# A change to a kernel

A Trainium2 kernel in raw Bass. Each change is traced through the code before it is run; then its result is given, and at the end why.

## The inputs

The reference program's inputs, by name, type and shape:

~~~text
L0_attn_inputs: float32 [16, 256, 128]
L0_attn_Wq: float32 [128, 32]
L0_attn_Wk: float32 [128, 32]
L0_attn_Wvdown: float32 [128, 32]
L0_attn_Wvup: float32 [32, 128]
L0_ffn_w_gate: int32 [384, 128]
L0_ffn_w_up: int32 [384, 128]
L0_ffn_w_down: int32 [128, 384]
L1_attn_Wq: float32 [4, 128, 128]
L1_attn_Wk: float32 [4, 128, 128]
L1_attn_Wv: float32 [4, 128, 128]
L1_attn_Wo: float32 [4, 128, 128]
L1_attn_bo: float32 [4, 128]
L1_attn_ln1_g: float32 [4, 128]
L1_attn_ln1_b: float32 [4, 128]
L1_attn_W1: float32 [4, 128, 512]
L1_attn_b1: float32 [4, 512]
L1_attn_W2: float32 [4, 512, 128]
L1_attn_b2: float32 [4, 128]
L1_attn_ln2_g: float32 [4, 128]
L1_attn_ln2_b: float32 [4, 128]
L1_ffn_phi: float32 [128, 64, 32]
L1_ffn_W: float32 [64, 128, 128]
L1_ffn_b: float32 [64, 128]
L2_attn_Wq: float32 [128, 128]
L2_attn_Wk: float32 [128, 128]
L2_attn_Wv: float32 [128, 128]
L2_attn_Wo: float32 [128, 128]
L2_ffn_w1: float32 [128, 512]
L2_ffn_b1: float32 [512]
L2_ffn_w2: float32 [512, 128]
L2_ffn_b2: float32 [128]
L3_attn_in_proj_w: float32 [128, 512]
L3_attn_conv_w: float32 [256, 4]
L3_attn_conv_b: float32 [256]
L3_attn_B_proj_w: float32 [128, 1024]
L3_attn_C_proj_w: float32 [128, 1024]
L3_attn_dt_bias: float32 [16]
L3_attn_A_log: float32 [16]
L3_attn_D_param: float32 [16]
L3_attn_out_proj_w: float32 [256, 128]
L3_attn_resid_mix_m: float32 [2, 128]
L3_attn_mamba_scale: float32 [128]
L3_attn_m_fc_w: float32 [128, 512]
L3_attn_m_proj_w: float32 [512, 128]
L3_attn_m_mlp_scale: float32 [128]
L3_attn_resid_mix_a: float32 [2, 128]
L3_attn_q_w: float32 [128, 128]
L3_attn_k_w: float32 [128, 32]
L3_attn_v_w: float32 [128, 32]
L3_attn_o_w: float32 [128, 128]
L3_attn_q_gain: float32 [16]
L3_attn_attn_scale: float32 [128]
L3_attn_a_fc_w: float32 [128, 512]
L3_attn_a_proj_w: float32 [512, 128]
L3_attn_a_mlp_scale: float32 [128]
L3_ffn_gate_w: float32 [128, 8]
L3_ffn_w1: float32 [8, 128, 512]
L3_ffn_w2: float32 [8, 512, 128]
~~~

## The kernel

This version passes the check below. Parts that the changes do not touch are left out, as marked.

~~~python
from contextlib import ExitStack
import numpy as np
import concourse.bass as bass
from concourse import mybir
F32 = mybir.dt.float32
BF16 = mybir.dt.bfloat16
I32 = mybir.dt.int32
ALU = mybir.AluOpType
ACT = mybir.ActivationFunctionType
X_AX = mybir.AxisListType.X
NEG = -3.0e38
FMIN = float(np.finfo(np.float32).min)
EPS = float(np.finfo(np.float32).eps)
# ... lines 14 to 20 stand in the diff
        at[name] = (off, n)
        off += n
    return at, off
WA, NA = layout([("wq0", 32), ("wk0", 32), ("wvd", 128), ("wvu", 128)]
# ... lines 25 to 31 stand in the diff
                 ("qkv", 192), ("ow", 128)])
# ... lines 33 to 39 stand in the diff
                  ("mq", 2), ("mqs", 2), ("mk", 4), ("mks", 4), ("one", 4), ("at2", 2), ("one16", 1), ("at16", 4),
                  ("bm64", 32), ("bm16", 64), ("iota", 128), ("mrow", 112), ("mcol", 16), ("mrowT", 112), ("mcolT", 16)])
LAST = "last"
class Signal:
    def __init__(self, sem, table):
# ... lines 45 to 47 left out
    def inc(self, key=LAST):
        self.n += 1
        if key != LAST:
            assert self.strict or key not in self.at, key
            self.at[key] = self.n
        return self.sem, 1
# ... lines 54 to 63 left out
    def wait_ge(self, sig, key=LAST):
        v = sig.val(key)
        if self.met.get(id(sig), 0) < v:
            self.met[id(sig)] = v
            self.e.wait_ge(sig.sem, v)
    def wait_dma(self, sem, v=16):
        if self.met.get(id(sem), 0) < v:
            self.met[id(sem)] = v
            self.e.wait_ge(sem, v)
# ... lines 73 to 79 left out
class Lane:
    def __init__(self, n, mem, ps, rs, x, signals, banks=None, first=0):
        self.n, self.M, self.ps, self.r, self.x = n, mem, ps, rs, x
        self.P, self.A, self.D, self.G = signals
# ... lines 84 to 86 left out
    def bank(self, pe, i, sig, key):
        self.banks.fill(pe, self.first + i, sig, key)
        return self.ps[i]
# ... lines 90 to 103 left out
def v4(ps):
    return ps[:, :].rearrange("p (t c) -> p t c", c=128)
def rep4(v):
    return v.unsqueeze(1).to_broadcast([128, 4, 128])
def build(nc, tables, wa, wb, wc, wd, wm, wi, ve, co, step, xin, out):
    ctx = ExitStack()
    with ctx:
        def sb(name, shape, dt=F32):
            return ctx.enter_context(nc.sbuf_tensor(name, shape, dt))
        XA = sb("XA", [128, 32, 128])
        LN = sb("LN", [128, LANES * LW])
        wAB = sb("wAB", [128, 8192])
# ... lines 116 to 118 left out
        MISC = sb("MISC", [128, 228])
# ... lines 120 to 122 left out
        PS = ctx.enter_context(nc.psum_tensor("ps", [128, 4096], F32))
        psum = [PS[:, 512 * i:512 * i + 512] for i in range(8)]
        def sem(name):
            return ctx.enter_context(nc.semaphore(name))
        def signals(name):
            return [Signal(sem(f"{name}{n}"), tables.setdefault(f"{name}{n}", {})) for n in range(LANES + 1)]
        PD, AD, DD, GD = signals("pe_done"), signals("act_done"), signals("dve_done"), signals("pool_done")
        got_co, got_wa0, got_wa, got_step, got_ve = (sem(f"got_{n}") for n in ("co", "wa0", "wa", "step", "ve"))
        got_wi, got_phi, got_wc, got_wm, stored = (sem(f"got_{n}") for n in ("wi", "phi", "wc", "wm", "out"))
        got_x = [sem(f"got_x{n}") for n in range(8)]
        got_w = [sem(f"got_w{n}") for n in range(4)]
        got_we = [sem(f"got_we{n}") for n in range(8)]
        def wv(name):
            for tab, t, base in ((WA, wAB, 0), (WM, wAB, 4096), (WC, wCs, 0), (VE, vecs, 0), (CO, cons, 0)):
                if name in tab:
                    o, n = tab[name]
                    return t[:, base + o:base + o + n]
            raise KeyError(name)
        def w3(name):
            return wv(name).rearrange("p (j c) -> p j c", c=128)
        ident = wv("ident")
# ... lines 144 to 161 left out
        def dve_norm(dve, c, k, src, dst, rms=False, eps=1e-5):
# ... lines 163 to 180 left out
            dve.wait_ge(c.G, (k, "rstd"))
            for i in range(4):
                rs = r[:, 40 + i:41 + i]
# ... lines 184 to 189 left out
        def pool_norm(pool, c, k):
            pool.wait_ge(DD[LANES], "mhalf")
            pool.wait_ge(c.D, (k, "var"))
            pool.e.tensor_tensor(c.r[:, 40:44], c.r[:, 36:40], mhalf, ALU.pow).then_inc(*c.G.inc((k, "rstd")))
            yield
        def dve_post(dve, c, k, X, Y):
            yield from dve_norm(dve, c, k, Y, Y)
            dve.wait_ge(c.D)
            dve.e.tensor_tensor(X, X, Y, ALU.add).then_inc(*c.D.inc((k, "x")))
# ... lines 199 to 205 left out
        def act_copy(act, c, k, dst, ps, fill, done):
            act.wait_ge(c.P, named(k, fill))
            act.e.copy(dst, ps).then_inc(*c.A.inc(named(k, done)))
        def dve_copy(dve, c, k, dst, ps, fill, done):
            dve.wait_ge(c.P, named(k, fill))
            dve.e.tensor_copy(dst, ps).then_inc(*c.D.inc(named(k, done)))
# ... lines 212 to 241 left out
        def idle(n):
            for _ in range(n):
                yield
# ... lines 245 to 339 left out
        def pe_values(pe, quads, window):
            po = spare(6)
# ... lines 342 to 348 left out
        def dve_attend(dve, k, quads, nb, nw):
# ... lines 350 to 359 left out
            for t in range(-nb - 1, n + 4):
# ... lines 361 to 385 left out
                if w is not None:
# ... lines 387 to 390 left out
                    dve.e.reciprocal(RL, sums[:, :, :, qs[0].l:qs[-1].l + 1:max(1, qs[-1].l - qs[0].l)]).then_inc(*D4.inc())
# ... lines 392 to 397 left out
        def act_attend(act, k, quads, nb, nw):
            n = len(quads)
            for t in range(n + 4):
                w, on = window_at(t, nw, quads), done_at(t - 3, nb, nw, quads)
                if t < n:
                    act.wait_ge(P4, (k, t, "first"))
                    act.e.activation(PT[t % 4][:, 0:2, :], pair(4), ACT.Exp).then_inc(*A4.inc())
# ... lines 405 to 418 left out
        def views01(c):
            M = c.M
# ... lines 421 to 739 left out
        def act_l0(act, c, g):
# ... lines 741 to 750 left out
            for b in range(2):
                for qt in range(2):
# ... lines 753 to 755 left out
                    act.e.activation(sc, sc, ACT.Exp, bias=st[:, 3 * qt:3 * qt + 1],
                                     accum_out=st[:, 3 * qt + 1:3 * qt + 2]).then_inc(*c.A.inc((k, t, "exp")))
# ... lines 758 to 891 left out
        def views23(c):
            M = c.M
# ... lines 894 to 1010 left out
        def pe_scan(pe, c, k, b, v, kn, km):
# ... lines 1012 to 1075 left out
            for hh in range(2):
                pe.wait_ge(c.G, (k, hh, "gated"))
# ... lines 1078 to 1085 left out
        def dve_scan(dve, c, k, b, v, kn):
            VT, Z = v["VT"], v["Z"]
            dve.wait_ge(DD[LANES], "drev")
            dve.wait_ge(c.G, (k[0], "scan", "zeros"))
            for j in range(2):
                dve.wait_ge(c.P, (k, j, "vt"))
                vt = c.ps[j][:, 0:256]
                if j == 0:
                    dve.e.tensor_tensor(v["xr"].rearrange("p (h d) -> p h d", d=16), vt.rearrange("p (h d) -> p h d", d=16),
                                        DREV.unsqueeze(2).to_broadcast([128, 16, 16]), ALU.mult).then_inc(
# ... lines 1096 to 1100 left out
            for hh in range(2):
                kh = (k, hh)
                yt = v["yt"][hh]
                yield
                yield
                for j in range(2):
                    for odd in range(2):
                        n0 = 8 * odd + 4 * hh
                        dve.wait_ge(DD[LANES], ("lm", n0 + 3))
# ... lines 1110 to 1116 left out
                    else:
                        dve.wait_ge(AD[LANES], "dout")
                        dve.wait_ge(c.P, (kh, "off_pe"))
                        if hh:
                            dve.wait_ge(c.G, (k, 0, "sum"))
# ... lines 1122 to 1124 left out
                    dve.e.scalar_tensor_tensor(yt[:, j * 128:(j + 1) * 128], VT[:, hh, gl], wv("dpar")[:, hh:hh + 1],
                                               c.ps[0][:, 0:128], ALU.mult, ALU.add).then_inc(*c.D.inc((kh, j, "y")))
                    yield
                    if j == 0:
                        dve.wait_ge(c.P, (kh, "hs_pe"))
                        dve.e.tensor_tensor(v["HS"], c.ps[1][:, 0:128].rearrange("p (j c) -> p j c", j=4),
                                            wv("bm64").unsqueeze(1).to_broadcast([128, 4, 32]), ALU.mult).then_inc(
# ... lines 1132 to 1135 left out
            dve.e.tensor_tensor(tmp, c.ps[0][:, 0:256].rearrange("p (t c) -> p t c", t=2),
                                wv("msc").unsqueeze(1).to_broadcast([128, 2, 128]), ALU.mult).then_inc(*c.D.inc((k, "out")))
            dve.wait_ge(c.D)
            dve.e.tensor_tensor(Z[:, 2 * b:2 * b + 2, :], Z[:, 2 * b:2 * b + 2, :], tmp, ALU.add).then_inc(*c.D.inc())
            yield
        def act_scan(act, c, k, v):
            yield
            for hh in range(2):
# ... lines 1144 to 1152 left out
                act.e.copy(v["BB"], c.ps[1][:, :]).then_inc(*c.A.inc((kh, "bT")))
# ... lines 1154 to 1158 left out
        def pool_scan(pool, c, k, b, v, kn):
            yield
            for hh in range(2):
                kh, yt = (k, hh), v["yt"][hh]
# ... lines 1163 to 1165 left out
                pool.e.tensor_tensor(yt[:, 128:256], yt[:, 128:256], v["off"], ALU.add).then_inc(*c.G.inc((k, hh, "sum")))
                pool.wait_ge(c.G, (k, hh, "sum"))
                pool.e.tensor_tensor(yt, yt, v["GT"][:, hh, 256 * b:256 * b + 256], ALU.mult).then_inc(
# ... lines 1169 to 1171 left out
        def mixed(dve, c, k, dst, a_, ra, b_, rb, tmp):
            dve.e.tensor_tensor(v4(tmp), b_, rep4(rb), ALU.mult).then_inc(*c.D.inc())
            dve.e.tensor_tensor(dst, a_, rep4(ra), ALU.mult).then_inc(*c.D.inc())
            dve.wait_ge(c.D)
            dve.e.tensor_tensor(dst, dst, v4(tmp), ALU.add).then_inc(*c.D.inc((k, "mixed")))
        def scaled(dve, c, k, fill, done, Z, rep, tmp):
            dve.wait_ge(c.P, (k, fill))
            dve.e.tensor_tensor(v4(tmp), v4(c.ps[0]), rep4(rep), ALU.mult).then_inc(*c.D.inc((k, done)))
            dve.wait_ge(c.D)
            dve.e.tensor_tensor(Z, Z, v4(tmp), ALU.add).then_inc(*c.D.inc())
# ... lines 1182 to 1205 left out
        def act_keys(act, c, k, v, name, fill):
            act.wait_ge(c.P, (k, fill))
            for r in range(4):
                ins = act.e.activation(v["KA"][r], c.ps[1][:, :], ACT.Identity, scale=wv(name)[:, r:r + 1],
                                       bias=wv("one")[:, r:r + 1])
# ... lines 1211 to 1219 left out
        def dve_mid(dve, c, g):
# ... lines 1221 to 1230 left out
            dve.wait_dma(got_ve)
            dve.wait_ge(c.P, (k, "sum"))
            dve.e.tensor_tensor(O4, v4(c.ps[0]), rep4(wv("l2b2")), ALU.add).then_inc(*c.D.inc((k, "y")))
# ... lines 1234 to 1241 left out
            for n in range(2):
# ... lines 1243 to 1246 left out
                dve.e.tensor_scalar(v["VT"][:, n, :], v["RAW"][:, n, :], w4[:, 3:4], wv("convb")[:, n:n + 1], ALU.mult,
                                    ALU.add).then_inc(*c.D.inc())
# ... lines 1249 to 1264 left out
            for t in range(4):
# ... lines 1266 to 1269 left out
                dve.e.tensor_reduce(rb[:, 20 * t:20 * t + 20], b_.rearrange("p (h d) -> p h d", d=8), X_AX,
                                    ALU.add).then_inc(*c.D.inc())
            dve.wait_ge(c.D)
            dve.e.tensor_scalar(rb, rb, 0.125, EPS, ALU.mult, ALU.add).then_inc(*c.D.inc((k, "ms")))
            yield
            dve.wait_ge(c.A, (k, "rms"))
            dve.e.reciprocal(rb, rb).then_inc(*c.D.inc())
            r4 = rb.rearrange("p (t c) -> p t c", c=20)
            dve.wait_ge(c.D)
            dve.e.scalar_tensor_tensor(r4[:, :, 0:16], r4[:, :, 0:16], float(np.float32(8.0 ** -0.5)),
                                       wv("qg").unsqueeze(1).to_broadcast([128, 4, 16]), ALU.mult, ALU.mult).then_inc(
# ... lines 1281 to 1283 left out
            dve.e.tensor_tensor(qk, qk, rb.unsqueeze(2).to_broadcast([128, 80, 8]), ALU.mult).then_inc(*c.D.inc())
            for t in range(4):
# ... lines 1286 to 1299 left out
                dve.e.tensor_tensor(xb, r3[:, :, 4:8], u3[:, :, 4:8], ALU.subtract).then_inc(*c.D.inc())
# ... lines 1301 to 1303 left out
                dve.e.tensor_copy(kr4, k3_.unsqueeze(2).to_broadcast([128, 4, 4, 8])).then_inc(
# ... lines 1305 to 1314 left out
        def act_l2_in(act, c, g):
# ... lines 1316 to 1322 left out
            act.wait_ge(c.G, (k, "zeros"))
            act_copy(act, c, k, heads_of(v, 0, 4), c.ps[0][:, :].rearrange("p (x r d) -> p x r d", r=4, d=8), "vp_pe", "vp")
            yield
        def act_mid(act, c, g):
# ... lines 1327 to 1343 left out
            for n in range(2):
                act.wait_ge(c.P, (k, "val", n))
                act.e.copy(v["RAW"][:, n, :], c.ps[n][:, :]).then_inc(*c.A.inc((k, "raw", n)))
# ... lines 1347 to 1361 left out
            for g2 in range(2):
                p3 = c.ps[g2][:, 0:384].rearrange("p (t c) -> p t c", c=192)
                act.wait_ge(c.G, (k, "zeros"))
# ... lines 1365 to 1382 left out
        def pool_values(pool, c, k, v):
            pool.e.memset(v["VH"], 0.0).then_inc(*c.G.inc())
            x = v["VH"][:, :, 8:9]
            pool.wait_ge(c.G)
# ... lines 1387 to 1393 left out
        def pool_mid(pool, c, g):
# ... lines 1395 to 1402 left out
            pool.e.memset(v["XV"], 0.0).then_inc(*c.G.inc((g, "scan", "zeros")))
# ... lines 1404 to 1412 left out
        def pool_l3_out(pool, c, g):
            yield from pool_norm(pool, c, (g, "am"))
            yield from idle(3)
            yield from pool_norm(pool, c, (g, "l3p"))
            yield
        XTA, YA = LN[:, 0:4096], LN[:, 8192:12288].rearrange("p (b m e) -> p b m e", b=16, m=2)
        ZX = LN[:, 4096:8192].rearrange("p (t c) -> p t c", c=128)
        XN4 = ZX.rearrange("p (b m) d -> p b m d", m=2)
        phi = wAB[:, 0:2048]
        MR = MISC[:, 4:36].rearrange("p (m b) -> p m b", m=2)
        LS = MISC[:, 36:68].rearrange("p (m b) -> p m b", m=2)
        def chains(banks=None):
# ... lines 1425 to 1439 stand in the diff
            pe_tr4(pe, c, k, zx[:, 4 * g:4 * g + 4, :], 0, c.A)
            yield
        def act_in(act, c, k, g, zx, xta):
            yield
            act_copy(act, c, k, xta[:, 512 * g:512 * g + 512], c.ps[0][:, :], "tr", "xT")
            yield
        def dve_in(dve, c, k, g, zx, xta):
            yield from dve_norm(dve, c, k, XG[g], zx[:, 4 * g:4 * g + 4, :])
            yield
# ... lines 1449 to 1474 stand in the diff
                                          views2(c, mt)["D3"][:, 4 * g + i, :], start=mt == 0, stop=mt == 1)
# ... lines 1476 to 1635 stand in the diff
            for i in range(4):
                t = 4 * g + i
                dve.e.tensor_scalar(YG[:, i, :], YG[:, i, :], LS[:, t % 2, t // 2:t // 2 + 1], None, ALU.mult).then_inc(
                    *c.D.inc())
            yield from dve_post(dve, c, (g, "so"), XG[g], YG)
        def pool_out(pool, c, g):
            yield from pool_norm(pool, c, (g, "so"))
        YS = LN[:, 0:8192].rearrange("p (e q d) -> p e q d", e=8, q=8)
        WE = [LN[:, 8192 + 1024 * e:9216 + 1024 * e] for e in range(8)]
# ... lines 1645 to 1656 left out
        def pe_route(pe):
            D, P = DD[LANES], PD[LANES]
            pe.wait_dma(got_ve)
# ... lines 1660 to 1679 left out
        def act_route(act):
            act.wait_ge(DD[LANES], "gap")
            act.e.activation(PRB, PRB, ACT.Exp).then_inc(*AD[LANES].inc("pexp"))
        def dve_route(dve):
# ... lines 1684 to 1688 left out
            dve.e.tensor_reduce(st4[:, 0:32], p3, X_AX, ALU.max).then_inc(*D.inc())
            dve.wait_ge(D)
            dve.e.tensor_tensor(s3, p3, st4[:, 0:32].unsqueeze(2).to_broadcast([128, 32, 8]), ALU.subtract).then_inc(
                *D.inc("gap"))
            dve.wait_ge(AD[LANES], "pexp")
            dve.e.tensor_reduce(st4[:, 32:64], s3, X_AX, ALU.add).then_inc(*D.inc())
            dve.wait_ge(D)
            dve.e.reciprocal(st4[:, 32:64], st4[:, 32:64]).then_inc(*D.inc())
# ... lines 1697 to 1744 left out
        def pe_put(pe, c):
            n = c.n
            o4 = HB[n].rearrange("p (e m t) -> p e m t", e=8, m=2)
            for q in (n, n + 4):
# ... lines 1749 to 1758 left out
                for it in range(16):
                    pe.wait_ge(DD[it % 4], (("ex", it), "y"))
# ... lines 1761 to 1802 left out
        def dve_take(dve, c):
            n = c.n
            oh = [HB[n][:, 0:512], HB[n][:, 512:1024]]
            dve.wait_ge(DD[LANES], "RK")
# ... lines 1807 to 1824 left out
        def dve_put(dve, c):
            n, r = c.n, c.r
            for q in (n, n + 4):
                k = ("put", q)
                og = [LN[:, 30720 + 512 * n:31232 + 512 * n], LN[:, 16384 + 512 * q:16896 + 512 * q]]
                for m in range(2):
                    for eh in range(2):
# ... lines 1832 to 1835 left out
                        else:
                            for b in range(16):
                                dve.wait_ge(PD[b % 4], (("take", b), "taken", 1))
# ... lines 1839 to 1865 left out
                dve.e.tensor_scalar(sb_[:, 8:12], sb_[:, 4:8], EPSB, None, ALU.add).then_inc(*c.D.inc((k, "evar")))
# ... lines 1867 to 1873 left out
                dve.e.reciprocal(r[:, 40:44], sb_[:, 12:16]).then_inc(*c.D.inc())
# ... lines 1875 to 1879 left out
                dve.e.tensor_tensor(XG[q], XG[q], YB, ALU.add).then_inc(*c.D.inc((k, "out")))
# ... lines 1881 to 1884 left out
        def run_lanes(make, eng, lag, ls=None):
            together([chain(make, eng, c, (c.n, c.n + 4)) for c in ls or lanes()], lag)
        def run_in(make, eng, ph, zx, xta, ls=None):
# ... lines 1888 to 1910 left out
        def pe_program(e):
# ... lines 1912 to 1940 left out
            pe.wait_ge(DD[LANES], "RK")
            ls = lanes(Banks())
            for make in (pe_take, pe_expert, pe_put):
                together([make(pe, c) for c in ls], 1)
        def act_program(e):
            act = Engine(e)
            act.wait_dma(got_co)
            act.wait_ge(PD[LANES], "wv_pe")
            act.e.copy(WV, psum[0][:, 0:128]).then_inc(*AD[LANES].inc("wv"))
# ... lines 1950 to 1967 left out
            ls = lanes()
            for make in (act_take, act_expert, act_put):
                together([make(act, c) for c in ls], 1)
        def dve_program(e):
            dve = Engine(e)
            dve.e.memset(mhalf, -0.5).then_inc(*DD[LANES].inc("mhalf"))
            dve.wait_dma(got_wi)
            dve.e.tensor_scalar(WGU, WI_S, float(np.float32(1.0 / 127.0)), None, ALU.mult).then_inc(
                *DD[LANES].inc("wgu"))
            def attend(ka, quads, nb, nw):
                dve_attend(dve, ka, quads, nb, nw)
            phase1(dve, lanes(), dve_l0, dve_l1_in, dve_l1_out, attend)
            ended(DD, "p1")
            sync_all(dve, "p1")
            run_in(dve_in, dve, "in2", ZX, XTA)
            ended(DD, "p2in")
# ... lines 1984 to 1990 stand in the diff
            run_lanes(dve_out, dve, 1)
            ended(DD, "p2")
            sync_all(dve, "p2")
            phase3(dve, lanes(), dve_l2_in, dve_mid, dve_l3_out, attend)
            ended(DD, "p3")
            sync_all(dve, "p3")
            run_in(dve_in, dve, "in4", ZX4, XTA4)
            ended(DD, "p4in")
            sync_all(dve, "p4in")
            dve_route(dve)
            ls = lanes()
            for make in (dve_take, dve_expert, dve_put):
                together([make(dve, c) for c in ls], 1)
        def pool_program(e):
# ... lines 2005 to 2017 left out
            ended(GD, "p3")
            sync_all(pool, "p3")
            run_in(pool_in, pool, "in4", ZX4, XTA4)
            ended(GD, "p4in")
        def sp_program(e):
            sp = Engine(e)
            xrows = xin.rearrange("b (t p) d -> p (b t) d", p=128)
            def load_x(g):
                e.dma_start(XA[:, 4 * g:4 * g + 4, :], xrows[:, 4 * g:4 * g + 4, :]).then_inc(got_x[g], 16)
# ... lines 2027 to 2032 stand in the diff
            e.dma_start(wAB[:, 0:320], wa[:, 0:320]).then_inc(got_wa0, 16)
            e.dma_start(WI_S, wi).then_inc(got_wi, 16)
            load_x(2)
            load_x(3)
            e.dma_start(STEPM, step).then_inc(got_step, 16)
            e.dma_start(vecs[:, :], ve).then_inc(got_ve, 16)
            e.dma_start(wAB[:, 320:NA], wa[:, 320:NA]).then_inc(got_wa, 16)
            for g in range(4, 8):
                load_x(g)
            sync_all(sp, "p1")
            e.dma_start(phi, wb[:, 0:2048]).then_inc(got_phi, 16)
            for q in range(4):
# ... lines 2045 to 2051 stand in the diff
            sync_all(sp, "p3")
            for x in range(8):
                e.dma_start(WE[x], wd[:, 1024 * x:1024 * (x + 1)]).then_inc(got_we[x], 16)
            for q in range(8):
                sp.wait_ge(DD[q % 4], (("put", q), "out"))
                e.dma_start(orows[:, 4 * q:4 * q + 4, :], XG[q]).then_inc(stored, 16)
            sp.wait_dma(stored, 16 * 8)
# ... lines 2059 to 2115 left out
def kernel(**inputs):
# ... lines 2117 to 2120 left out
    I = {k: _np.asarray(v) for k, v in inputs.items()}
# ... lines 2122 to 2134 left out
    def heads(v):
        return _np.concatenate([rep(v), _np.repeat(v, 16).reshape(2, 128).T], axis=1)
    def spread(w):
        a = _np.zeros((128, 4, 32), _np.float32)
        a[:, :, 0:16] = w[:, 0:64].reshape(128, 4, 16)
        return a.reshape(128, 128)
    pa = {"wq0": I["L0_attn_Wq"], "wk0": I["L0_attn_Wk"], "wvd": I["L0_attn_Wvdown"].T, "wvu": I["L0_attn_Wvup"]}
    for i in range(4):
        q, k, v = I["L1_attn_Wq"][i], I["L1_attn_Wk"][i], I["L1_attn_Wv"][i]
        pa[f"l1q{i}"], pa[f"l1k{i}"] = spread(q), spread(k)
        pa[f"l1vqk{i}"] = _np.concatenate([v, q[:, 64:], k[:, 64:]], axis=1)
        o = I["L1_attn_Wo"][i].reshape(2, 4, 16, 128)
# ... lines 2147 to 2153 stand in the diff
          "bp": I["L3_attn_B_proj_w"], "cp": I["L3_attn_C_proj_w"], "outp": ktiles(I["L3_attn_out_proj_w"]),
          "qkv": _np.concatenate([I["L3_attn_q_w"], I["L3_attn_k_w"], I["L3_attn_v_w"]], axis=1),
          "ow": I["L3_attn_o_w"]}
    pd = {}
    for e in range(8):
        pd[f"w1{e}"], pd[f"w2{e}"] = I["L3_ffn_w1"][e], ktiles(I["L3_ffn_w2"][e])
    pm = {"mfc": I["L3_attn_m_fc_w"], "mpj": ktiles(I["L3_attn_m_proj_w"]),
          "afc": I["L3_attn_a_fc_w"], "apj": ktiles(I["L3_attn_a_proj_w"])}
    pi = {"wg": I["L0_ffn_w_gate"].T, "wu": I["L0_ffn_w_up"].T, "wd": ktiles(I["L0_ffn_w_down"].T)}
    pv = {"ln1g": I["L1_attn_ln1_g"].T, "ln1b": I["L1_attn_ln1_b"].T, "ln2g": I["L1_attn_ln2_g"].T,
          "ln2b": I["L1_attn_ln2_b"].T,
          "b1": I["L1_attn_b1"].reshape(4, 4, 128).transpose(2, 0, 1).reshape(128, 16),
          "l2b1": I["L2_ffn_b1"].reshape(4, 128).T,
# ... lines 2167 to 2173 stand in the diff
          "ra1": rep(I["L3_attn_resid_mix_a"][1]), "asc": rep(I["L3_attn_attn_scale"]),
          "amsc": rep(I["L3_attn_a_mlp_scale"])}
    arrays = {
        "wa": pack(WA, NA, pa), "wb": pack(WB, NB, pb), "wc": pack(WC, NC, pc), "wd": pack(WD, ND, pd), "wm": pack(WM, NM, pm),
        "wi": pack(WI, NI, pi, _np.int32), "ve": pack(VE, NV, pv), "co": shape_constants(), "step": step_constant(),
        "xin": _np.ascontiguousarray(I["L0_attn_inputs"]),
# ... lines 2180 to 2189 left out
~~~

## The check

Each version is built for the chip and then run in the instruction-level simulator with its race detector on. The run must end, and the outputs must be finite and agree with the reference within bounds. A version can fail by a data race, a semaphore race, a deadlock, NaN or inf, wrong values, a read of memory that it has not written, or a refusal by the build. The simulator fills memory that was never written with NaN and refuses most reads of bytes that still belong to an earlier tile. The race detector takes semaphore waits and drains, with what follows from them, as order. Queue order serves between TensorE's matmuls and transposes, except in the row-tile case below; on another engine it does not order a compute instruction's write after an earlier compute instruction's read, whatever the distance. It also counts as data races, when nothing orders them, two engines on one PSUM bank and 32-partition quadrant, reads included; two matmuls from different row tiles of one tiling mode into one bank and quadrant; and two Pool instructions in which different Q7 cores both read or both write the same 16 partitions, the cores being counted from each operand's start partition. A wait on an engine's compute instruction covers its earlier compute instructions. Most reads of SBUF or PSUM bytes last written under another tensor's name are refused, padding included.

## Change 1, to the kernel above

~~~diff
--- before.py
+++ after.py
@@ -14,7 +14,7 @@
 EPSB = 1.0013580322265625e-05
 LANES = 4
 LW = 8192
-LAG1, LAG2, LAG3 = 1, 9, 1
+LAG1, LAG2, LAG3 = 1, 7, 1
 def layout(pieces):
     at, off = {}, 0
     for name, n in pieces:
@@ -25,7 +25,7 @@
                 + [(f"{n}{i}", w) for i in range(4)
                    for n, w in (("l1q", 128), ("l1k", 128), ("l1vqk", 256), ("l1o", 128), ("l1w1", 512), ("l1w2", 512))]
                 + [("bo", 512), ("b2", 512)])
-WB, NB = layout([("phi", 2048), ("W", 8192)])
+WB, NB = layout([("phi", 2048), ("W", 8192), ("b", 2048)])
 WM, NM = layout([("mfc", 512), ("mpj", 512), ("afc", 512), ("apj", 512)])
 WC, NC = layout([("l2q", 128), ("l2k", 128), ("l2v", 128), ("l2o", 128), ("l2w1", 512), ("l2w2", 512),
                  ("inp", 512), ("bp", 1024), ("cp", 1024), ("outp", 256),
@@ -33,7 +33,7 @@
 WD, ND = layout([(f"{n}{e}", 512) for e in range(8) for n in ("w1", "w2")])
 WI, NI = layout([("wg", 384), ("wu", 384), ("wd", 384)])
 VE, NV = layout([("ln1g", 4), ("ln1b", 4), ("ln2g", 4), ("ln2b", 4), ("b1", 16), ("l2b1", 4), ("convw", 8),
-                 ("convb", 2), ("dpar", 2), ("mb", 64), ("dt", 18), ("al", 18),
+                 ("convb", 2), ("dpar", 2), ("dt", 18), ("al", 18),
                  ("qg", 16), ("gate", 8), ("l2b2", 128), ("rm0", 128), ("rm1", 128),
                  ("msc", 128), ("mmsc", 128), ("ra0", 128), ("ra1", 128), ("asc", 128), ("amsc", 128)])
 CO, NCO = layout([("ident", 128), ("dif", 128), ("tri", 128), ("rev", 1), ("cos", 8), ("sin", 8),
@@ -1425,15 +1425,18 @@
             return [Lane(n, LN[:, 12288 + 8192 * n:20480 + 8192 * n], psum[4 * n:4 * n + 4], RS[:, 2 * n:2 * n + 2, :],
                          M1[:, 128 * n:128 * n + 128], (PD[n], AD[n], DD[n], GD[n]), banks, 4 * n) for n in range(2)]
         def views2(c, mt):
-            L, D = c.M[:, 2048 * mt:2048 * mt + 2048], c.M[:, 4096 + 2048 * mt:6144 + 2048 * mt]
-            return {"L3": L.rearrange("p (b s) -> p b s", b=16), "Ls": L.rearrange("p (b s) -> p s b", b=16),
+            E, D = c.M[:, 2048 * mt:2048 * mt + 2048], c.M[:, 4096 + 2048 * mt:6144 + 2048 * mt]
+            SL = LN[:, 28672 + 2048 * c.n:30720 + 2048 * c.n]
+            return {"E3": E.rearrange("p (b s) -> p b s", b=16),
                     "D": D, "D3": D.rearrange("p (b s) -> p b s", b=16), "Ds": D.rearrange("p (b s) -> p s b", b=16),
-                    "SL": LN[:, 28672 + 2048 * c.n:30720 + 2048 * c.n].rearrange("p (b s) -> p b s", b=16),
-                    "yt": c.M[:, 4096:6144].rearrange("p (b s) -> p b s", b=16),
-                    "ym": c.M[:, 6144:8192].rearrange("p (b e) -> p b e", b=16),
-                    "eT": [wAB[:, 4096 + 1024 * c.n + 512 * i:4608 + 1024 * c.n + 512 * i] for i in range(2)],
+                    "SL": SL.rearrange("p (b s) -> p b s", b=16),
+                    "eT": [SL[:, 512 * i:512 * i + 512] for i in range(4)],
+                    "ym": c.M[:, 4096:6144].rearrange("p (b e) -> p b e", b=16),
                     "mb": c.x.unsqueeze(1).to_broadcast([128, 16, 128]),
+                    "mb4": c.x.unsqueeze(1).to_broadcast([128, 4, 128]),
                     "tm": c.r[:, mt, 0:16], "al": c.r[:, mt, 16:32], "rs": c.r[:, mt, 32:48], "nm": c.r[:, mt, 48:64]}
+        def logits(c):
+            return PS[:, 2048 * c.n:2048 * c.n + 2048]
         def pe_in(pe, c, k, g, zx, xta):
             yield
             pe.wait_ge(c.D, (k, "normed", 3))
@@ -1449,26 +1452,50 @@
         def pool_in(pool, c, k, g, zx, xta):
             yield from pool_norm(pool, c, k)
             yield
+        def pe_logits(pe, c, k, q, mt):
+            pe.wait_dma(got_phi)
+            for g in range(4):
+                ps = c.bank(pe, g, c.A, (k, mt, "D"))
+                for i in range(4):
+                    t = 2 * (4 * g + i) + mt
+                    ins = pe.e.matmul(ps[:, i * 128:(i + 1) * 128], XTA[:, t * 128:(t + 1) * 128],
+                                      phi[:, q * 128:(q + 1) * 128], start=i == 0, stop=i == 3)
+            ins.then_inc(*c.P.inc((k, mt, "logit")))
+        def pe_less_max(pe, c, k, mt):
+            pe.wait_ge(c.D, (k, mt, "nmb"))
+            pe.wait_ge(c.D, (k, mt, "tm"))
+            pe.wait_ge(c.A, (k, mt, "E"))
+            for g in range(4):
+                ins = pe.e.matmul(c.ps[g].rearrange("p (b s) -> p b s", b=4), ident, views2(c, mt)["mb4"], start=False,
+                                  stop=True, skip_group_check=True)
+            ins.then_inc(*c.P.inc((k, mt, "less")))
+        def pe_e_tr(pe, c, k, r):
+            m, gp = r // 2, r % 2
+            E3 = views2(c, m)["E3"]
+            pe.wait_ge(c.A, (k, m, "E"))
+            for n in range(2):
+                ps = c.bank(pe, n, c.A, (k, r, "eT", n))
+                for i in range(4):
+                    ins = pe.e.transpose(ps[:, i * 128:(i + 1) * 128], E3[:, 8 * gp + 4 * n + i, :], ident)
+                ins.then_inc(*c.P.inc((k, r, "e_tr", n)))
         def pe_unit(pe, c, q):
             v, k = views2(c, 0), ("smoe", q)
-            side = [c.A, c.D]
-            for mt in range(2):
-                pe.wait_dma(got_phi)
-                for g in range(4):
-                    ps = c.bank(pe, g, side[g % 2], (k, mt, "L", g))
-                    for i in range(4):
-                        t = 2 * (4 * g + i) + mt
-                        ins = pe.e.matmul(ps[:, i * 128:(i + 1) * 128], XTA[:, t * 128:(t + 1) * 128],
-                                          phi[:, q * 128:(q + 1) * 128], start=True, stop=True)
-                    ins.then_inc(*c.P.inc((k, mt, "logit", g)))
-                yield
-                yield
-                yield
-                yield
+            pe_logits(pe, c, k, q, 0)
+            yield
+            yield
+            yield
+            pe_less_max(pe, c, k, 0)
+            pe_logits(pe, c, k, q, 1)
+            yield
+            yield
+            yield
+            pe_less_max(pe, c, k, 1)
+            yield
+            yield
             for mt in range(2):
                 pe.wait_ge(c.G, (k, mt, "disp"))
             for g in range(4):
-                ps = c.bank(pe, g, side[g % 2], (k, "SL", g))
+                ps = c.bank(pe, g, c.A, (k, "SL", g))
                 for i in range(4):
                     for mt in range(2):
                         ins = pe.e.matmul(ps[:, i * 128:(i + 1) * 128], XN4[:, 4 * g + i, mt, :],
@@ -1476,160 +1503,167 @@
                 ins.then_inc(*c.P.inc((k, "slots", g)))
             yield
             W = wAB[:, 2048 + 512 * (q % 4):2560 + 512 * (q % 4)]
-            pe.wait_dma(got_w[q % 4], 16 * (1 + q // 4))
-            for i in range(4):
-                ps = c.bank(pe, i, c.A, (k, "yt", i))
-                pe.wait_ge(c.A, (k, "SL", 2))
-                pe.wait_ge(c.D, (k, "SL", 3))
-                pe.e.matmul(ps[:, :].rearrange("p (b s) -> p b s", b=16), W[:, i * 128:(i + 1) * 128],
-                            v["SL"][:, :, i * 32:(i + 1) * 32], start=True, stop=True).then_inc(*c.P.inc((k, "W", i)))
-            yield
-            pe.wait_ge(c.A, (k, "yt", 3))
+            pe.wait_dma(got_w[q % 4], 32 * (1 + q // 4))
             for g in range(4):
-                ps = c.bank(pe, g, side[g % 2], (k, "ym", g))
-                for i in range(4):
-                    ins = pe.e.transpose(ps[:, i * 128:(i + 1) * 128], v["yt"][:, 4 * g + i, :], ident)
-                ins.then_inc(*c.P.inc((k, "yt_tr", g)))
-            yield
-            for m in range(2):
-                E3 = views2(c, m)["L3"]
-                pe.wait_ge(c.A, (k, m, "E"))
-                for gp in range(2):
-                    for n in range(2):
-                        g = 2 * gp + n
-                        ps = c.bank(pe, n, side[n], (k, m, "eT", g))
-                        for i in range(4):
-                            ins = pe.e.transpose(ps[:, i * 128:(i + 1) * 128], E3[:, 4 * g + i, :], ident)
-                        ins.then_inc(*c.P.inc((k, m, "e_tr", g)))
-                    yield
-                    for n in range(2):
-                        g = 2 * gp + n
-                        ps = c.bank(pe, 2 + n, c.D, (k, m, "ya", g))
-                        pe.wait_ge(side[n], (k, m, "eT", g))
-                        pe.wait_ge(side[n], (k, "ym", g))
-                        for i in range(4):
-                            ins = pe.e.matmul(ps[:, i * 128:(i + 1) * 128], v["eT"][n][:, i * 128:(i + 1) * 128],
-                                              v["ym"][:, 4 * g + i, :], start=True, stop=True)
-                        ins.then_inc(*c.P.inc((k, m, "po", g)))
-                    yield
+                ps = c.bank(pe, g, c.D, (k, "ym", g))
+                pe.wait_ge(c.A, (k, "SL", g))
+                for b in range(4):
+                    for i in range(4):
+                        ins = pe.e.matmul(ps[32 * i:32 * i + 32, b * 128:(b + 1) * 128],
+                                          v["SL"][:, 4 * g + b, i * 32:(i + 1) * 32], W[:, i * 128:(i + 1) * 128],
+                                          start=True, stop=True)
+                ins.then_inc(*c.P.inc((k, "W", g)))
+            yield
+            pe_e_tr(pe, c, k, 0)
+            yield
+            for r in range(4):
+                if r < 3:
+                    pe_e_tr(pe, c, k, r + 1)
+                for n in range(2):
+                    g = 2 * (r % 2) + n
+                    ps = c.bank(pe, 2 + n, c.D, (k, r, "ya", n))
+                    pe.wait_ge(c.A, (k, r, "eT", n))
+                    pe.wait_ge(c.D, (k, "ym", g))
+                    for i in range(4):
+                        ins = pe.e.matmul(ps[:, i * 128:(i + 1) * 128], v["eT"][2 * (r % 2) + n][:, i * 128:(i + 1) * 128],
+                                          v["ym"][:, 4 * g + i, :], start=True, stop=True)
+                    ins.then_inc(*c.P.inc((k, r, "po", n)))
+                yield
+        def act_weights(act, c, k, q, mt):
+            v = views2(c, mt)
+            if q:
+                act.wait_ge(c.D, (k, mt, "al"))
+                act.e.activation(v["al"], v["al"], ACT.Exp).then_inc(*c.A.inc((k, mt, "alexp")))
+            act.wait_ge(c.D, (k, mt, "nmb"))
+            for b in range(16):
+                ins = act.e.activation(v["E3"][:, b, :], logits(c)[:, 128 * b:128 * b + 128], ACT.Exp,
+                                       bias=v["nm"][:, b:b + 1], accum_out=v["rs"][:, b:b + 1])
+            ins.then_inc(*c.A.inc((k, mt, "E")))
+        def act_dispatch(act, c, k, mt):
+            act.wait_ge(c.P, (k, mt, "less"))
+            act.e.activation(views2(c, mt)["D"], logits(c), ACT.Exp).then_inc(*c.A.inc((k, mt, "D")))
+        def act_eT(act, c, k, r):
+            for n in range(2):
+                act.wait_ge(c.P, (k, r, "e_tr", n))
+                act.e.copy(views2(c, 0)["eT"][2 * (r % 2) + n], c.ps[n][:, :]).then_inc(*c.A.inc((k, r, "eT", n)))
         def act_unit(act, c, q):
             k = ("smoe", q)
-            for mt in range(2):
-                v = views2(c, mt)
-                for g in (0, 2):
-                    act_copy(act, c, k, v["L3"][:, 4 * g:4 * g + 4, :], v4(c.ps[g]), (mt, "logit", g), (mt, "L", g))
-                yield
-                act.wait_ge(c.D, (k, mt, "D"))
-                act.e.activation(v["D"], v["D"], ACT.Exp).then_inc(*c.A.inc((k, mt, "Dexp")))
-                yield
-                if q:
-                    act.wait_ge(c.D, (k, mt, "al"))
-                    act.e.activation(v["al"], v["al"], ACT.Exp).then_inc(*c.A.inc((k, mt, "alexp")))
-                act.wait_ge(c.D, (k, mt, "nm"))
-                for b in range(16):
-                    ins = act.e.activation(v["L3"][:, b, :], v["L3"][:, b, :], ACT.Exp, bias=v["nm"][:, b:b + 1],
-                                           accum_out=v["rs"][:, b:b + 1])
-                ins.then_inc(*c.A.inc((k, mt, "E")))
-                yield
-                yield
+            yield
+            yield
+            act_weights(act, c, k, q, 0)
+            yield
+            act_dispatch(act, c, k, 0)
+            yield
+            yield
+            act_weights(act, c, k, q, 1)
+            yield
+            act_dispatch(act, c, k, 1)
+            yield
+            yield
             v = views2(c, 0)
-            for g in (0, 2):
+            for g in range(4):
                 act_copy(act, c, k, v["SL"][:, 4 * g:4 * g + 4, :], v4(c.ps[g]), ("slots", g), ("SL", g))
             yield
-            act.wait_dma(got_ve)
-            for i in range(4):
-                act.wait_ge(c.P, (k, "W", i))
-                act.e.activation(v["yt"][:, :, i * 32:(i + 1) * 32], c.ps[i][:, :].rearrange("p (b s) -> p b s", b=16),
-                                 ACT.Identity, bias=wv("mb")[:, 4 * q + i:4 * q + i + 1]).then_inc(
-                    *c.A.inc((k, "yt", i)))
-            yield
-            for g in (0, 2):
-                act_copy(act, c, k, v["ym"][:, 4 * g:4 * g + 4, :], v4(c.ps[g]), ("yt_tr", g), ("ym", g))
-            yield
-            for m in range(2):
-                for g in (0, 2):
-                    act_copy(act, c, k, v["eT"][0], c.ps[0][:, :], (m, "e_tr", g), (m, "eT", g))
-                    yield
-                    yield
+            yield
+            act.wait_ge(c.P, (k, "W", 3))
+            act_eT(act, c, k, 0)
+            yield
+            for r in range(4):
+                if r < 3:
+                    if r:
+                        act.wait_ge(c.P, (k, r - 1, "po", 1))
+                    act_eT(act, c, k, r + 1)
+                yield
+        def dve_maxima(dve, c, k, q, mt):
+            v, before, other = views2(c, mt), ("smoe", q - 1), DD[(q - 1) % 2]
+            tm, al, mr = v["tm"], v["al"], MR[:, mt, :]
+            dve.wait_ge(c.P, (k, mt, "logit"))
+            dve.wait_ge(c.D)
+            dve.e.tensor_reduce(tm, logits(c).rearrange("p (b s) -> p b s", b=16), X_AX, ALU.max).then_inc(
+                *c.D.inc((k, mt, "tm")))
+            if q:
+                dve.wait_ge(other, (before, mt, "mr"))
+                dve.wait_ge(c.D)
+                dve.e.tensor_tensor(tm, tm, mr, ALU.max).then_inc(*c.D.inc())
+                dve.wait_ge(c.D)
+                if q > 1:
+                    dve.wait_ge(c.G, (("smoe", q - 2), mt, "ls"))
+                dve.e.tensor_tensor(al, mr, tm, ALU.subtract).then_inc(*c.D.inc((k, mt, "al")))
+            dve.wait_ge(c.D)
+            dve.e.tensor_copy(mr, tm).then_inc(*c.D.inc((k, mt, "mr")))
+            dve.e.tensor_scalar(v["nm"], tm, -1.0, None, ALU.mult).then_inc(*c.D.inc((k, mt, "nm")))
+        def dve_batch(dve, c, k, q, mt):
+            if mt or q > 1:
+                dve.wait_ge(c.G, (k, 0, "disp") if mt else (("smoe", q - 2), 1, "disp"))
+            dve.e.tensor_reduce(c.x, logits(c).rearrange("p (b s) -> p s b", b=16), X_AX, ALU.max, negate=True).then_inc(
+                *c.D.inc((k, mt, "nmb")))
+        def dve_sums(dve, c, k, mt):
+            dve.wait_ge(c.A, (k, mt, "D"))
+            dve.e.tensor_reduce(c.x, views2(c, mt)["Ds"], X_AX, ALU.add).then_inc(*c.D.inc())
+            dve.wait_ge(c.D)
+            dve.e.reciprocal(c.x, c.x).then_inc(*c.D.inc((k, mt, "m1")))
         def dve_unit(dve, c, q):
             k, before = ("smoe", q), ("smoe", q - 1)
             other = DD[(q - 1) % 2]
-            m1 = c.x
+            yield
+            dve_maxima(dve, c, k, q, 0)
+            dve_batch(dve, c, k, q, 0)
+            yield
+            yield
+            yield
+            dve_sums(dve, c, k, 0)
+            dve_maxima(dve, c, k, q, 1)
+            dve_batch(dve, c, k, q, 1)
+            yield
+            yield
+            yield
+            dve_sums(dve, c, k, 1)
+            yield
+            yield
+            v = views2(c, 0)
+            bias = wAB[:, 4096 + 128 * (q % 4):4224 + 128 * (q % 4)].unsqueeze(1).to_broadcast([128, 4, 128])
+            for g in range(4):
+                dve.wait_ge(c.P, (k, "W", g))
+                dve.e.tensor_tensor(v["ym"][:, 4 * g:4 * g + 4, :], v4(c.ps[g]), bias, ALU.add).then_inc(
+                    *c.D.inc((k, "ym", g)))
+            yield
+            yield
+            for r in range(4):
+                m = r // 2
+                al = views2(c, m)["al"]
+                if q:
+                    dve.wait_ge(c.A, (k, m, "alexp"))
+                for n in range(2):
+                    g = 2 * (r % 2) + n
+                    dve.wait_ge(c.P, (k, r, "po", n))
+                    if q == 0:
+                        ins = dve.e.tensor_copy(YA[:, 4 * g:4 * g + 4, m, :], v4(c.ps[2 + n]))
+                    else:
+                        dve.wait_ge(other, (before, r, "ya", n))
+                        for b in range(4 * g, 4 * g + 4):
+                            i = b % 4
+                            ins = dve.e.scalar_tensor_tensor(YA[:, b, m, :], YA[:, b, m, :], al[:, b:b + 1],
+                                                             c.ps[2 + n][:, i * 128:(i + 1) * 128], ALU.mult, ALU.add)
+                    ins.then_inc(*c.D.inc((k, r, "ya", n)))
+                yield
+        def pool_unit(pool, c, q):
+            k, before = ("smoe", q), ("smoe", q - 1)
+            yield from idle(4)
             for mt in range(2):
                 v = views2(c, mt)
-                for g in (1, 3):
-                    dve_copy(dve, c, k, v["L3"][:, 4 * g:4 * g + 4, :], v4(c.ps[g]), (mt, "logit", g), (mt, "L", g))
-                yield
-                tm, al, mr, ls = v["tm"], v["al"], MR[:, mt, :], LS[:, mt, :]
-                dve.wait_ge(c.A, (k, mt, "L", 2))
-                if mt or q > 1:
-                    dve.wait_ge(c.G, (k, 0, "disp") if mt else (("smoe", q - 2), 1, "disp"))
-                dve.wait_ge(c.D)
-                dve.e.tensor_reduce(m1, v["Ls"], X_AX, ALU.max).then_inc(*c.D.inc())
-                dve.wait_ge(c.D)
-                dve.e.tensor_tensor(v["D3"], v["L3"], v["mb"], ALU.subtract).then_inc(*c.D.inc((k, mt, "D")))
-                dve.e.tensor_reduce(tm, v["L3"], X_AX, ALU.max).then_inc(*c.D.inc())
-                dve.wait_ge(c.D)
-                if q:
-                    dve.wait_ge(other, (before, mt, "mr"))
-                    dve.e.tensor_tensor(tm, tm, mr, ALU.max).then_inc(*c.D.inc())
-                    dve.wait_ge(c.D)
-                    dve.e.tensor_tensor(al, mr, tm, ALU.subtract).then_inc(*c.D.inc((k, mt, "al")))
-                    dve.wait_ge(c.D)
-                dve.e.tensor_copy(mr, tm).then_inc(*c.D.inc((k, mt, "mr")))
-                dve.e.tensor_scalar(v["nm"], tm, -1.0, None, ALU.mult).then_inc(*c.D.inc((k, mt, "nm")))
-                yield
-                dve.wait_ge(c.A, (k, mt, "Dexp"))
-                dve.e.tensor_reduce(m1, v["Ds"], X_AX, ALU.add).then_inc(*c.D.inc())
-                dve.wait_ge(c.D)
-                dve.e.reciprocal(m1, m1).then_inc(*c.D.inc((k, mt, "m1")))
-                yield
-                dve.wait_ge(c.A, (k, mt, "E"))
-                if q:
-                    dve.wait_ge(other, (before, mt, "ls"))
-                    dve.e.tensor_tensor(ls, ls, al, ALU.mult).then_inc(*c.D.inc())
-                    dve.wait_ge(c.D)
-                    dve.e.tensor_tensor(ls, ls, v["rs"], ALU.add).then_inc(*c.D.inc((k, mt, "ls")))
-                else:
-                    dve.e.tensor_copy(ls, v["rs"]).then_inc(*c.D.inc((k, mt, "ls")))
-                yield
-            v = views2(c, 0)
-            for g in (1, 3):
-                dve_copy(dve, c, k, v["SL"][:, 4 * g:4 * g + 4, :], v4(c.ps[g]), ("slots", g), ("SL", g))
-            yield
-            yield
-            for g in (1, 3):
-                dve_copy(dve, c, k, v["ym"][:, 4 * g:4 * g + 4, :], v4(c.ps[g]), ("yt_tr", g), ("ym", g))
-            yield
-            for m in range(2):
-                al = views2(c, m)["al"]
-                for gp in range(2):
-                    dve_copy(dve, c, k, v["eT"][1], c.ps[1][:, :], (m, "e_tr", 2 * gp + 1), (m, "eT", 2 * gp + 1))
-                    yield
-                    for n in range(2):
-                        g = 2 * gp + n
-                        dve.wait_ge(c.P, (k, m, "po", g))
-                        if q == 0:
-                            ins = dve.e.tensor_copy(YA[:, 4 * g:4 * g + 4, m, :], v4(c.ps[2 + n]))
-                        else:
-                            dve.wait_ge(other, (before, m, "ya", g))
-                            for b in range(4 * g, 4 * g + 4):
-                                i = b % 4
-                                ins = dve.e.scalar_tensor_tensor(YA[:, b, m, :], YA[:, b, m, :], al[:, b:b + 1],
-                                                                 c.ps[2 + n][:, i * 128:(i + 1) * 128], ALU.mult, ALU.add)
-                        ins.then_inc(*c.D.inc((k, m, "ya", g)))
-                    yield
-        def pool_unit(pool, c, q):
-            k = ("smoe", q)
-            for mt in range(2):
-                v = views2(c, mt)
-                yield
-                yield
                 pool.wait_ge(c.D, (k, mt, "m1"))
                 pool.e.tensor_tensor(v["D3"], v["D3"], v["mb"], ALU.mult).then_inc(*c.G.inc((k, mt, "disp")))
-                yield
-                yield
-            yield from idle(11)
+                ls = LS[:, mt, :]
+                pool.wait_ge(c.A, (k, mt, "E"))
+                if q:
+                    pool.wait_ge(GD[(q - 1) % 2], (before, mt, "ls"))
+                    pool.e.tensor_tensor(ls, ls, v["al"], ALU.mult).then_inc(*c.G.inc())
+                    pool.wait_ge(c.G)
+                    pool.e.tensor_tensor(ls, ls, v["rs"], ALU.add).then_inc(*c.G.inc((k, mt, "ls")))
+                else:
+                    pool.e.tensor_copy(ls, v["rs"]).then_inc(*c.G.inc((k, mt, "ls")))
+                yield
+                yield from idle(2 if mt == 0 else 7)
         def dve_out(dve, c, g):
             dve.wait_ge(DD[LANES], "rls")
             YG = YA.rearrange("p b m e -> p (b m) e")[:, 4 * g:4 * g + 4, :]
@@ -1984,7 +2018,7 @@
             sync_all(dve, "p2in")
             together([chain(dve_unit, dve, c, range(c.n, 16, 2)) for c in chains()] + [dve_decay(dve)], LAG2)
             for mt in range(2):
-                dve.wait_ge(DD[1], (("smoe", 15), mt, "ls"))
+                dve.wait_ge(GD[1], (("smoe", 15), mt, "ls"))
             dve.e.reciprocal(LS, LS).then_inc(*DD[LANES].inc("rls"))
             for c in chains():
                 dve.wait_ge(c.D)
@@ -2027,6 +2061,8 @@
             def load_w(q):
                 e.dma_start(wAB[:, 2048 + 512 * (q % 4):2560 + 512 * (q % 4)],
                             wb[:, 2048 + 512 * q:2560 + 512 * q]).then_inc(got_w[q % 4], 16)
+                e.dma_start(wAB[:, 4096 + 128 * (q % 4):4224 + 128 * (q % 4)],
+                            wb[:, 10240 + 128 * q:10368 + 128 * q]).then_inc(got_w[q % 4], 16)
             e.dma_start(cons[:, :], co).then_inc(got_co, 16)
             load_x(0)
             load_x(1)
@@ -2045,7 +2081,7 @@
                 load_w(q)
             e.dma_start(wCs[:, :], wc).then_inc(got_wc, 16)
             for q in range(4, 16):
-                sp.wait_ge(PD[q % 2], (("smoe", q - 4), "W", 3))
+                sp.wait_ge(DD[q % 2], (("smoe", q - 4), "ym", 3))
                 load_w(q)
             sync_all(sp, "p2")
             e.dma_start(wAB[:, 4096:4096 + NM], wm).then_inc(got_wm, 16)
@@ -2147,7 +2183,9 @@
         pa[f"l1o{i}"] = o.transpose(1, 0, 2, 3).reshape(128, 128)
         pa[f"l1w1{i}"] = I["L1_attn_W1"][i]
         pa[f"l1w2{i}"] = ktiles(I["L1_attn_W2"][i])
-    pb = {"phi": I["L1_ffn_phi"].reshape(128, 2048), "W": I["L1_ffn_W"].transpose(1, 0, 2).reshape(128, 8192)}
+    pb = {"phi": I["L1_ffn_phi"].reshape(128, 2048), "W": I["L1_ffn_W"].transpose(1, 0, 2).reshape(128, 8192),
+          "b": _np.repeat(I["L1_ffn_b"].reshape(16, 4, 1, 128), 32, axis=2).reshape(16, 128, 128).transpose(1, 0, 2).reshape(
+              128, 2048)}
     pa["bo"], pa["b2"] = rep(I["L1_attn_bo"]), rep(I["L1_attn_b2"])
     pc = {"l2q": I["L2_attn_Wq"], "l2k": I["L2_attn_Wk"], "l2v": I["L2_attn_Wv"], "l2o": I["L2_attn_Wo"],
           "l2w1": I["L2_ffn_w1"], "l2w2": ktiles(I["L2_ffn_w2"]), "inp": I["L3_attn_in_proj_w"],
@@ -2167,7 +2205,7 @@
           "convw": I["L3_attn_conv_w"].reshape(2, 128, 4).transpose(1, 0, 2).reshape(128, 8),
           "convb": I["L3_attn_conv_b"].reshape(2, 128).T,
           "dpar": _np.repeat(I["L3_attn_D_param"], 16).reshape(2, 128).T,
-          "mb": I["L1_ffn_b"].T, "dt": heads(I["L3_attn_dt_bias"]), "al": heads(I["L3_attn_A_log"]),
+          "dt": heads(I["L3_attn_dt_bias"]), "al": heads(I["L3_attn_A_log"]),
           "qg": rep(I["L3_attn_q_gain"]), "gate": I["L3_ffn_gate_w"], "l2b2": rep(I["L2_ffn_b2"]), "rm0": rep(I["L3_attn_resid_mix_m"][0]),
           "rm1": rep(I["L3_attn_resid_mix_m"][1]), "msc": rep(I["L3_attn_mamba_scale"]),
           "mmsc": rep(I["L3_attn_m_mlp_scale"]), "ra0": rep(I["L3_attn_resid_mix_a"][0]),
~~~

### Trace

1. Hunks in order.
 - `LAG2` goes from 9 to 7.
 - `WB` gains "b" (offset 10240, width 2048); `VE` loses "mb".
 - `views2`: logits are no longer stored in SBUF. E is M[0:4096], D is M[4096:8192], `ym` is M[4096:6144], and the four `eT` lie in `SL`. `logits(c)` is four PSUM banks.
 - `pe_logits`, `pe_less_max`, `pe_e_tr` and `pe_unit` are new or rewritten, as are the ACT, DVE and Pool units. `LS` moves to Pool.
 - The final wait goes from `DD[1]` to `GD[1]`.
 - `load_w` issues two DMAs per load; SP waits on "ym" 3; the host packs "b".

2. Lag and segments. Does each engine's unit have equal length?
 - PE yields 3+3+2+1+1+1+4 = 15. ACT yields 2+1+2+1+2+2+1+4 = 15. DVE yields 1+3+3+2+2+4 = 15. Pool yields 4+1+2+1+7 = 15.
 - Segments are thus comparable: PE logits0 at 0, less0/logits1 at 3, less1 at 6, slots at 8, W at 9, e_tr0 at 10, rounds at 11 to 14. With lag 7, q=1 starts at step 7, q=2 at 15 and q=3 at 22.

3. Does the accumulate in `pe_less_max` land on set bits?
 - The logits use `start=i == 0, stop=i == 3`. i=0 clears the bank's bits and sets columns 0..127; i=1..3 find clear bits, overwrite and set them. All 512 columns are then set.
 - `start=False` with `ident` adds `mb4`, which holds minus the maximum, to every column. The Trainium skill's PSUM page states this add-where-set rule. Had each block used `start=True`, only the last would have been set. Values are right.

4. Bank conflicts on the logits.
 - DVE reads them for "tm", then for "nmb". ACT's E starts after `act.wait_ge(c.D, (k, mt, "nmb"))`, which covers both reads.
 - PE's less waits for "nmb", "tm" and "E". ACT's D waits for "less". logits1 refills only after (k, 0, "D"), the release named in `c.bank`; the body of `fill` is left out.
 - `logits(c)` is 2048·n, so chain 0 has banks 0-3 and chain 1 banks 4-7. One engine at a time.

5. Is the nested wait at segment 3 and 4 a cycle?
 - PE issues less0 before logits1 waits for ACT's D0, and D0 needs only less0.
 - On DVE, `dve_sums(k,0)` precedes `dve_batch` of mt=1, which waits for (k,0,"disp"). Pool issues disp after "m1" from that sums, before its own wait on "E". Every other wait points at an earlier segment.
 - Across chains, q=2's "mr" wait is at step 16 while q=1 produced it at 8; "ya" and "ls" are seven or eight steps apart likewise. SP's wait for q=4 needs ym of q=0 (step 9), and W of q=4 is used at step 39. No cycle.

6. `c.x` overwritten too early?
 - "nmb" for mt=0, q>1 waits for (q-2, 1, "disp"); for mt=1 it waits for (k, 0, "disp"). The sums write waits for A "D", which waited for "less", so PE has finished reading `mb4`. Reciprocal waits for `c.D`.

7. The small columns of `c.r`.
 - `al` is rewritten after `wait_ge(c.D)` (DVE reads of q-2 done) and G (q-2, mt, "ls") (Pool reads done); ACT's alexp was awaited by DVE in q-2.
 - `rs` is rewritten by ACT after "nmb", which follows that "ls" wait. `nm` is rewritten after P "logit", and PE's earlier less waited for that ACT E. Pool reads `al` after A "E", which on ACT follows alexp. At q=1 there is no earlier user in the chain.

8. `LS` on Pool. q=0 copies; q=1 waits for `GD[0]` (0, mt, "ls"), multiplies, waits `c.G`, adds. All operands start at partition 0, so each Q7 core keeps its own rows. DVE's reciprocal waits for `GD[1]` of q=15, which transitively holds q=14. SBUF only, legal for Pool.

9. `ym` over D of mt=0. DVE writes ym g after P "W" g. PE completes in order, so slots, the last reader of D, is done. ACT rewrites D in q+2 only after its "less", behind the po matmuls that read ym and that waited for the ym writes.

10. `eT` over `SL`.
 - eT0 waits `(k, "W", 3)`, so all SL reads are over. Slots are 2·(r%2)+n: r=2 reuses 0,1 after `act.wait_ge(c.P, (k, r - 1, "po", 1))` with r=1, i.e. po of round 0; r=3 waits for po 1. Next unit's SL copy waits for slots, behind po 3.
 - E is rewritten by ACT, which had awaited every e_tr. Round banks: 0,1 release on eT, 2,3 on ym then ya; e_tr0 waits for ym 0 and 1. Rounds 0 to 3 cover m=0 with g 0..3, then m=1.

11. Direct W matmul. Output `ps[32 * i:32 * i + 32, ...]`, K=128, M=32: four column tiles at 0, 32, 64, 96, one row tile. The TensorE page allows those starts. Each matmul is a whole group, and a later `start=True` clears bits, not data. Nothing accumulates there. Result row 32i+s, columns e, replaces the old product and its transpose.

12. Bias and DMA counts.
 - Host "b" becomes row 32i+s, column 128q+e of expert 4q+i, matching ym rows and the old `4 * q + i`. Source `wb[:, 10240 + 128 * q:...]` ends at 12288 = NB.
 - Each load adds 32; PE waits `32 * (1 + q // 4)`, which both DMAs must complete. The next load on that semaphore waits for ym 3, after W. Bias has no DVE DMA wait, but P "W" follows PE's. That ym wait also orders the bias read before its overwrite.
 - Region wAB[4096:4608] held p1 weights until sync "p1", and wm arrives only after sync "p2". The old `eT` there is gone.

13. Removed waits. `act.wait_dma(got_ve)` went with "mb", its only use in that unit. ACT's later uses of `vecs` are left out; vectors such as "ln1g" and "b1" are named for L1, so an earlier wait plus sync "p1" would cover them.

14. Operands. ym takes one PSUM input; the `scalar_tensor_tensor` takes one. Reduces span four banks, which the advanced page permits. `negate=True` and the 32-row outputs depend on builder checks not printed.

15. Forecast. No printed line leaves an access open. The riskiest new access is the PE add into logits that two engines read; `pe.wait_ge(c.A, (k, mt, "E"))` with "nmb" closes it. A refusal by the builder is the main residue, and a pass is expected.

Verdict before the run: it passes the check (chance of passing: 80 in 100).

### Result

The version passed the check. It also gave the right result on a Trainium2 chip.

## Why change 1 passed

A near version failed with a data race:

~~~text
PsumBankConflict: PSUM bank conflict (core 0): Activation READ(ps) and the earlier DVE READ(ps) both use PSUM bank 0, partitions 0-31, and nothing orders them: the earlier instruction is DVE instruction #2862 and engine Activation is only synchronized with DVE instructions through #2861.
Prior Instruction I-35326 : DVE TensorReduce out=[dt.float32@M1_set:[[384, 128], [1, 128]]] in=[dt.float32@ps_set:[[4096, 128], [1, 128], [128, 16]]] op=AluOpType.max axis=AxisListType.X negate=True  update:S[dve_done0]++1
[cut]
~~~

From that version to this one:

~~~diff
--- before.py
+++ after.py
@@ -1460,5 +1460,5 @@
                     t = 2 * (4 * g + i) + mt
                     ins = pe.e.matmul(ps[:, i * 128:(i + 1) * 128], XTA[:, t * 128:(t + 1) * 128],
-                                      phi[:, q * 128:(q + 1) * 128], start=True, stop=True)
+                                      phi[:, q * 128:(q + 1) * 128], start=i == 0, stop=i == 3)
             ins.then_inc(*c.P.inc((k, mt, "logit")))
         def pe_less_max(pe, c, k, mt):
@@ -1535,6 +1535,5 @@
                 act.wait_ge(c.D, (k, mt, "al"))
                 act.e.activation(v["al"], v["al"], ACT.Exp).then_inc(*c.A.inc((k, mt, "alexp")))
-            act.wait_ge(c.D, (k, mt, "nm"))
-            act.wait_ge(c.P, (k, mt, "logit"))
+            act.wait_ge(c.D, (k, mt, "nmb"))
             for b in range(16):
                 ins = act.e.activation(v["E3"][:, b, :], logits(c)[:, 128 * b:128 * b + 128], ACT.Exp,
@@ -1609,12 +1608,12 @@
             yield
             dve_maxima(dve, c, k, q, 0)
-            yield
             dve_batch(dve, c, k, q, 0)
+            yield
             yield
             yield
             dve_sums(dve, c, k, 0)
             dve_maxima(dve, c, k, q, 1)
-            yield
             dve_batch(dve, c, k, q, 1)
+            yield
             yield
             yield
~~~

The place most easily broken is the logits in PSUM, which DVE reduces twice and ACT reads by exponentiation. `dve_maxima` ends with "nm"; `dve_batch` then reduces the same four banks into `c.x` and signals "nmb". ACT's E now starts behind `act.wait_ge(c.D, (k, mt, "nmb"))`, so both DVE reads are complete, and DVE's own queue position of "nm" no longer serves as the guard.

Before E the near version waited for "nm" and "logit" (and, for q above 0, the earlier "al"), but not for "nmb". Its message fits: the DVE TensorReduce with `negate=True` (#2862) is the "nmb" reduce, while Activation was synchronized only through #2861, likely "nm". The two reads of bank 0, partitions 0-31, were unordered.

The deciding rule is stated by the message and by the Trainium skill's PSUM page: two engines on one bank and quadrant collide, reads against reads included.

The moved `yield` changes only where `dve_batch` is issued. The `start` edit concerns the accumulate: with `start=True` on each block, the page's zero-region rule leaves only the last block's bits set, so `pe_less_max` would overwrite the other columns. That fault in the near version was not run past the race.

The trace in hindsight. Step 4 decided it: it names both DVE reads and the "nmb" wait that covers them. Step 3 also found the `start` fault of the near version.

Step 5 is false in "Every other wait points at an earlier segment": several point into the same segment, such as ACT's dispatch on "less" (both 3), ACT's SL copy on "slots" (both 8) and DVE's ym on "W" (both 9). The producer does not wait for that consumer, so no cycle follows.

Steps 4 and 10 rest on the left-out `fill`, step 13 on left-out ACT waits, and step 14 on builder checks. The result settles that the builder accepts `negate=True`, `skip_group_check` and the 32-row outputs, and that the removed `got_ve` wait left no reported race.

To carry over. When a change lets ACT read a PSUM bank directly that DVE also reduces, check that ACT's waits, with what follows from them, cover the last DVE read of that bank before it, not merely the DVE instruction that produces ACT's operand.
